# A change to a kernel

A Trainium2 kernel in raw Bass. Each change is traced through the code before it is run; then its result is given, and at the end why.

## The inputs

From the reference program:

~~~python
kernel_name = 'mk_adaln_d1_jaxref_r8_fc2da2'
_drawn_inputs = setup_inputs
def setup_inputs(seed: int=0):
    np.random.seed(seed)
    _w = jnp.asarray
    def _L0_attn_setup():
        import math
        import jax, jax.numpy as jnp
        import numpy as np
        N_HEADS = 16
        LOCAL_HEADS = 8
        GLOBAL_HEADS = N_HEADS - LOCAL_HEADS
        WINDOW = 32
        NEG_INF = -1e+30
        key = jax.random.key(seed)
        ks = jax.random.split(key, 6)
        B, S, E = (1, 512, 128)
        inp = {'hidden_states': jax.random.normal(ks[0], (B, S, E), dtype=jnp.float32), 'Wq': jax.random.normal(ks[1], (E, E), dtype=jnp.float32) * (1.0 / math.sqrt(E)), 'Wk': jax.random.normal(ks[2], (E, E), dtype=jnp.float32) * (1.0 / math.sqrt(E)), 'Wv': jax.random.normal(ks[3], (E, E), dtype=jnp.float32) * (1.0 / math.sqrt(E)), 'Wo': jax.random.normal(ks[4], (E, E), dtype=jnp.float32) * (1.0 / math.sqrt(E)), 'bo': jnp.zeros((E,), dtype=jnp.float32)}
        return inp
    _L0_attn_in = _L0_attn_setup()
    def _L0_ffn_setup():
        import jax, jax.numpy as jnp
        import numpy as np
        E = 16
        H = 128
        F = 256
        TOP_K = 1
        B, S = (2, 128)
        key = jax.random.key(seed)
        ks = jax.random.split(key, 7)
        s = 0.02
        return {'hidden_states': jax.random.normal(ks[0], (B, S, H), jnp.float32), 'w_router': jax.random.normal(ks[1], (E, H), jnp.float32) * s, 'gate_up_proj': jax.random.normal(ks[2], (E, H, 2 * F), jnp.float32) * s, 'down_proj': jax.random.normal(ks[3], (E, F, H), jnp.float32) * s, 'w_gate': jax.random.normal(ks[4], (F, H), jnp.float32) * s, 'w_up': jax.random.normal(ks[5], (F, H), jnp.float32) * s, 'w_down': jax.random.normal(ks[6], (H, F), jnp.float32) * s}
    _L0_ffn_in = _L0_ffn_setup()
    _L0_c = _w((lambda *s: np.random.randn(*s).astype(np.float32) * 0.05)(4, 128))
    _L0_wmod = _w((lambda *s: np.random.randn(*s).astype(np.float32) * 0.05)(128, 6 * 128) * 128 ** (-0.5))
    _d = {'L0_attn_hidden_states': _L0_attn_in['hidden_states'], 'L0_attn_Wq': _L0_attn_in['Wq'], 'L0_attn_Wk': _L0_attn_in['Wk'], 'L0_attn_Wv': _L0_attn_in['Wv'], 'L0_attn_Wo': _L0_attn_in['Wo'], 'L0_attn_bo': _L0_attn_in['bo'], 'L0_ffn_w_router': _L0_ffn_in['w_router'], 'L0_ffn_gate_up_proj': _L0_ffn_in['gate_up_proj'], 'L0_ffn_down_proj': _L0_ffn_in['down_proj'], 'L0_ffn_w_gate': _L0_ffn_in['w_gate'], 'L0_ffn_w_up': _L0_ffn_in['w_up'], 'L0_ffn_w_down': _L0_ffn_in['w_down'], 'L0_c': _L0_c, 'L0_wmod': _L0_wmod}
    _x0 = _d['L0_attn_hidden_states']
    _d['L0_attn_hidden_states'] = jax.random.normal(jax.random.fold_in(jax.random.key(seed), 1), (4, 1024, 128), dtype=_x0.dtype)
    del _x0
    return _d
def setup_inputs(seed=0):
    import zlib
    import numpy as np
    out = dict(_drawn_inputs(seed))
    spreads = {'L0_attn_bo': (0.0, 0.324)}
    factors = {'L0_ffn_w_router': 8.0,
     'L0_ffn_gate_up_proj': 8.0,
     'L0_ffn_down_proj': 8.0,
     'L0_ffn_w_gate': 8.0,
     'L0_ffn_w_up': 8.0,
     'L0_ffn_w_down': 8.0}
    for name, (base, spread) in spreads.items():
        noise = np.random.default_rng([zlib.crc32(name.encode()), seed]).standard_normal(out[name].shape)
        drawn = base * np.exp(spread * noise) if base else spread * noise
        out[name] = jnp.asarray(drawn.astype(out[name].dtype))
    for name, factor in factors.items():
        out[name] = (out[name] * factor).astype(out[name].dtype)
    return out
~~~

## The kernel

This version passes the check below. Parts that the changes do not touch are left out, as marked.

~~~python
from contextlib import ExitStack
import concourse.bass as bass
from concourse import mybir
F32 = mybir.dt.float32
BF16 = mybir.dt.bfloat16
I32 = mybir.dt.int32
ALU = mybir.AluOpType
ACT = mybir.ActivationFunctionType
AX = mybir.AxisListType
P = 128
B, S, E = 4, 1024, 128
TPB = S // P
NT = B * TPB
H, D, WINDOW = 16, 8, 32
SCALE = D ** -0.5
NEG = -1e30
EPS = 1e-5
NE, F = 16, 256
NPART = 3
KS = NPART * NPART * D
KM = KS + NPART
# ... lines 22 to 27 stand in the diff
REGION = B * S + P
RW = E + 1
HALF = 512
def adaln_kernel(nc, x, wqT, wkT, wvT, woT, bo, wrT, gate_up, down, wgT, wuT, wdT, cT, wmod, out):
    ctx = ExitStack()
    with ctx:
        def sb(name, shape, dt=F32):
            return ctx.enter_context(nc.sbuf_tensor(name, shape, dt))
        def sem(name):
            return ctx.enter_context(nc.semaphore(name))
        psum = ctx.enter_context(nc.psum_tensor("psum", [P, 8, HALF], F32))
        q_parts_d = nc.dram_tensor("q_parts_d", [H, NPART, D, B * S], BF16, kind="Internal").ap()
        k_parts_d = nc.dram_tensor("k_parts_d", [H, NPART, D, B * S], BF16, kind="Internal").ap()
        v_d = nc.dram_tensor("v_d", [B, P, TPB * H * VW], F32, kind="Internal").ap()
        x_sb = sb("x_sb", [P, NT, E])
        ident = sb("ident", [P, P])
        identb = sb("identb", [P, P], BF16)
        mask_qk = sb("mask_qk", [P, P], BF16)
        mask_kq = sb("mask_kq", [P, P], BF16)
        mask_lq = sb("mask_lq", [P, TPB, 2 * WINDOW], BF16)
        mask_lk = sb("mask_lk", [P, 2, BAND], BF16)
        mod_cols = sb("mod_cols", [P, 4, B])
        mod_rows = sb("mod_rows", [P, B, 4, E])
        attn_sb = sb("attn_sb", [P, NT, E])
# ... lines 52 to 80 stand in the diff
    ve = part(TPB)
    rstd = part(TPB)
    xn = part(TPB * E).rearrange("p (t e) -> p t e", t=TPB)
    hT = part(S)
    mod_b = part(2)
# ... lines 86 to 138 stand in the diff
                               pattern=[[1, P]], channel_multiplier=-1).then_inc(s_const, 1)
            pool.wait_ge(s_const, 4)
            for j in range(P // WINDOW):
                rows = mask_lq[j * WINDOW:(j + 1) * WINDOW]
                pool.affine_select(out=rows, in_=rows, compare_op=ALU.is_ge, fill=NEG, base=0,
                                   pattern=[[0, TPB], [1, 2 * WINDOW]], channel_multiplier=-1).then_inc(s_const, 1)
                pool.wait_ge(s_const, 5 + 2 * j)
                pool.affine_select(out=rows, in_=rows, compare_op=ALU.is_ge, fill=NEG, base=WINDOW,
                                   pattern=[[0, TPB], [-1, 2 * WINDOW]], channel_multiplier=1).then_inc(s_const, 1)
                pool.wait_ge(s_const, 6 + 2 * j)
            pool.affine_select(out=mask_lk[:, :, :], in_=mask_lk[:, :, :], compare_op=ALU.is_ge, fill=NEG, base=0,
                               pattern=[[0, 2], [1, BAND]], channel_multiplier=-1).then_inc(s_const, 1)
            pool.wait_ge(s_const, 13)
# ... lines 152 to 291 stand in the diff
                for c in range(2):
                    for t in range(4):
# ... lines 294 to 299 stand in the diff
    ([(2, 0, 384, 0)], (2, 1, 1)),
    ([(3, 0, 512, 0)], (3, 1, 1)),
    ([(4, 0, 512, 0)], (4, 1, 1)),
    ([(5, 0, 512, 0)], (5, 1, 1)),
    ([(6, 0, 512, 0)], (6, 1, 1)),
    ([(7, 0, 512, 0)], (7, 1, 1)),
# ... lines 306 to 308 left out
G, L = 0, 1
# ... lines 310 to 315 left out
def slot_steps(with_next):
    steps = []
    for kb in range(TPB):
        for part in range(4 if kb < 4 else 2):
# ... lines 320 to 343 left out
    for i, step in enumerate(steps):
        mixed.append(step)
        spent += cost(step)
        while ahead and (spent >= each or i >= spread):
            mixed.append(ahead.pop(0))
            spent -= each
        if step == ("weigh_l", 5):
            mixed.append(("turn_m", G))
# ... lines 352 to 358 stand in the diff
        at[0] += n
# ... lines 360 to 367 stand in the diff
    maxima = [part(4 * 12).rearrange("p (h n) -> p h n", h=4) for _ in (G, L)]
    left = [part(4 * TPB).rearrange("p (h t) -> p h t", h=4) for _ in (G, L)]
    m_parts = [part(NPART * 4 * TPB // 2).bitcast(BF16).rearrange("p (i h t) -> p i h t", i=NPART, h=4) for _ in (G, L)]
# ... lines 371 to 377 stand in the diff
    s_weigh = sem("weighed")
    s_out_free = sem("outputs_copied")
    s_max = [sem("global_maxima_ready"), sem("local_maxima_ready")]
    s_pairs = sem("maxima_paired")
    s_zero = sem("zeros_made")
    s_split = sem("maxima_split_steps")
# ... lines 384 to 396 left out
    with nc.Block() as block:
        @block.sync
        def _(sp):
            def load(b, u, quad):
                h0, to = 4 * (u + NU * quad), slice(4 * quad, 4 * quad + 4)
                cols = bass.ds(b * S, S)
                def parts(of, i0, i1):
                    return of[h0:h0 + 4, i0:i1, :, cols].rearrange("h i d s -> (i d) h s")
                for r in range(NPART):
                    row = r * NPART * D
                    sp.dma_start(q_rep[u][row:row + NPART * D, to, :], parts(q_parts_d, 0, NPART)).then_inc(s_load[u][quad], 16)
                    cut = row + (NPART - r) * D
                    sp.dma_start(k_rep[u][row:cut, to, :], parts(k_parts_d, r, NPART)).then_inc(s_load[u][quad], 16)
                    if r:
                        sp.dma_start(k_rep[u][cut:row + NPART * D, to, :], parts(k_parts_d, 0, r)).then_inc(s_load[u][quad], 16)
                vals = v_d[bass.ds(b, 1)].rearrange("o p (t h w) -> (o p) t h w", t=TPB, h=H)
                sp.dma_start(v_u[u][:, :, to, :], vals[:, :, h0:h0 + 4, :]).then_inc(s_load[u][quad], 16)
            def rows(u, quad, unit):
                sp.wait_ge(s_mrows[quad], unit + 1)
                for i in range(NPART):
# ... lines 417 to 427 stand in the diff
            sp.wait_ge(s_zero, 3)
            sp.dma_start(sorted_d[NE * REGION:, :].rearrange("(r p) e -> p r e", p=P),
                         dense_w["blank"][:, NE:2 * NE, :]).then_inc(s_blank, 16)
            def slot(b, u, s, more):
                rows(u, L, s)
                if not isinstance(b, int):
                    sp.wait_ge(s_weigh, s * STEPS + TPB + 2)
                    load(b + 1, u, G)
                if more:
                    rows(1 - u, G, s + 1)
                if not isinstance(b, int):
# ... lines 439 to 442 left out
            for quad in (G, L):
                sp.wait_ge(s_m[quad], B * NU * ROWS + 16 * quad)
        @block.gpsimd
        def _(pool):
            def split(quad, unit):
                pool.wait_ge(s_max[quad], unit + 1)
                m = maxima[quad][:, :, 0:TPB]
                n = unit * 8 + quad * 4
                pool.tensor_tensor(m_parts[quad][:, 0], zero, m, ALU.subtract).then_inc(s_split, 1)
                pool.wait_ge(s_split, n + 1)
                pool.tensor_tensor(left[quad], m, m_parts[quad][:, 0], ALU.add).then_inc(s_split, 1)
                pool.wait_ge(s_split, n + 2)
                pool.tensor_tensor(m_parts[quad][:, 1], zero, left[quad], ALU.subtract).then_inc(s_split, 1)
                pool.wait_ge(s_split, n + 3)
                pool.tensor_tensor(left[quad], left[quad], m_parts[quad][:, 1], ALU.add).then_inc(s_split, 1)
                pool.wait_ge(s_split, n + 4)
                pool.tensor_tensor(m_parts[quad][:, 2], zero, left[quad], ALU.subtract).then_inc(s_mparts[quad], 1)
            pool.memset(zero, 0.0).then_inc(s_zero, 1)
            pool.memset(dense_w["blank"][:, :, 0:E], 0.0).then_inc(s_zero, 1)
# ... lines 462 to 470 stand in the diff
                                   ALU.mult).then_inc(s_dense_steps, 1)
                pool.tensor_tensor(dense_w["wd_gated"][:, b], dense_w["wd"][:, :, :],
                                   mod_rows[:, b, 3:4, :].broadcast_to([P, 2, E]), ALU.mult).then_inc(s_dense_steps, 1)
        @block.scalar
        def _(act):
            act.sem_inc(s_exp, 2)
            act.sem_inc(s_out_free, 1)
            def slot(b, u, s, more):
                n = r = turned = 0
                for step in slot_steps(more):
# ... lines 481 to 483 left out
                    elif step[0] in ("score_g", "score_l"):
# ... lines 485 to 488 left out
                        first = step[0] == "score_l" or step[2] == 0
# ... lines 490 to 494 left out
                        elif step[1] < 4:
                            cols = S - step[1] * P
                            dst = to[:, step[2], 0:cols]
                            src = psum[:, bank:bank + 2, :].rearrange("p a q -> p (a q)")[:, 0:cols]
                        else:
                            cols = S - step[1] * P
                            dst = to[:, 2 * step[2]:2 * step[2] + 2, 0:cols]
                            src = psum[:, bank:bank + 2, 0:cols]
                        act.activation(dst, src, ACT.Exp).then_inc(s_exp, 1)
                        n += 1
                    elif step[0] == "out":
                        act.wait_ge(s_weigh, s * STEPS + (step[1] + 1) * TPB + 2)
                        act.wait_ge(s_ring, RING_A + s * RING + turned)
                        act.activation(o_sb, psum[:, 6:8, :].rearrange("p a q -> p (a q)"), ACT.Copy).then_inc(s_out_free, 1)
            over_slots(act, slot)
# ... lines 510 to 517 stand in the diff
                bank = psum[:, 4 + pair]
                dve.wait_ge(s_ring, n + 1)
                if kind == "max_g":
                    _, h, i = step
                    pieces, (first, by, count) = MAX_BANKS[i]
                    cols = pieces[0][2]
                    dve.tensor_reduce(maxima[G][:, h, first:first + by * (count - 1) + 1:by],
                                      bank[:, 0:count * cols].rearrange("p (c k) -> p c k", c=count), AX.X,
# ... lines 526 to 530 left out
                elif kind == "turn_m":
                    quad = step[1]
                    if s is not None:
                        dve.wait_ge(s_m[quad], (s + 1) * ROWS if quad == G else s * ROWS + 16)
                    dve.tensor_copy(m_rows[quad][0:96, :], bank.bitcast(BF16)[0:96, 0:P]).then_inc(s_mrows[quad], 1)
                    dve.wait_ge(s_mrows[quad], 1 if s is None else s + 2 - quad)
                    dve.sem_inc(s_ring_free, 1)
            def after(step, n):
                if step == ("max_g", 3, len(MAX_BANKS) - 1):
                    dve.wait_ge(s_ring_free, n + 3)
                    m = maxima[G]
                    dve.tensor_tensor(m[:, :, 4:8], m[:, :, 4:8], m[:, :, 8:12], ALU.max).then_inc(s_max[G], 1)
                elif step == ("max_l", 3):
                    dve.wait_ge(s_ring_free, n + 3)
                    dve.sem_inc(s_max[L], 1)
# ... lines 546 to 548 left out
            def slot(b, u, s, more):
                n = 0
                for step in slot_steps(more):
# ... lines 552 to 555 left out
                    elif step[0] == "turn_o":
                        _, quad, c = step
# ... lines 558 to 570 left out
        def _(pe):
# ... lines 572 to 574 left out
            def run(step, u, batch, unit, n, pair):
# ... lines 576 to 578 left out
                if step == ("max_l", 0):
                    pe.wait_ge(s_load[u][L], (batch + 1) * LOADS)
                if kind == "turn_m":
                    quad = step[1]
                    pe.wait_ge(s_mparts[quad], unit + 1)
                    bank = ring_bank(n, pair)
                    pe.transpose(bank.bitcast(BF16)[0:96, 0:P], m_parts[quad].rearrange("p i h t -> p (i h t)"),
                                 identb[:, :]).then_inc(s_ring, 1)
# ... lines 587 to 597 left out
                else:
                    _, h = step
                    pe.matmul(bank, identb[:, :], mask_lq[:, :, :].rearrange("p t k -> p (t k)"), start=True, stop=False,
                              skip_group_check=True)
                    for t in range(TPB):
                        for j in range(P // WINDOW):
                            q0 = t * P + j * WINDOW
                            k0 = max(q0 - WINDOW, 0)
                            c0 = t * 2 * WINDOW + k0 - (q0 - WINDOW)
                            cols = q0 + WINDOW - k0
                            mm = pe.matmul(bank[j * WINDOW:(j + 1) * WINDOW, c0:c0 + cols],
                                           q_rep[u][0:KS, 4 + h, q0:q0 + WINDOW], k_rep[u][0:KS, 4 + h, k0:k0 + cols],
# ... lines 610 to 616 stand in the diff
                n = r = 0
                for step in slot_steps(more):
                    kind = step[0]
                    if kind == "score_g":
                        _, kb, i = step
                        if kb == 0 and i == 0:
                            pe.wait_ge(s_m[G], (s + 1) * ROWS)
                        pe.wait_ge(s_exp, s * SCORES + n + 1)
                        cols = S - kb * P
                        for h in ([i] if kb < 4 else [2 * i, 2 * i + 1]):
                            for c0 in range(0, cols, HALF):
# ... lines 628 to 636 left out
                    elif kind == "score_l":
                        kt = step[1]
                        if kt == 0:
                            pe.wait_ge(s_m[L], (s + 1) * ROWS + 16)
# ... lines 641 to 668 left out
                    elif kind == "weigh_l":
# ... lines 670 to 674 left out
                        for half in range(2):
# ... lines 676 to 678 left out
                            first = kt == 0 or (half == 1 and kt == 3)
# ... lines 680 to 684 left out
                    elif kind == "turn_o":
                        _, quad, c = step
# ... lines 687 to 698 left out
def feed_forward(nc, sem, psum, work, x_sb, attn_sb, ident, mod_cols, mod_rows, dense_w, gate_up, down,
                 sorted_d, expert_d, out):
    at = [0]
    def part(n, dt=F32):
        a = work[:, at[0]:at[0] + n]
        at[0] += n
        return a
# ... lines 706 to 710 left out
    at[0] = behind
    tables(nc, sem, dense_w, sorted_d, free_row, expert, tile_row, part)
    at[0] = behind
    experts(nc, sem, psum, ident, sorted_d, expert_d, w_all, expert, tile_row, part)
    combine(nc, sem, x_sb, attn_sb, mod_rows, expert_d, out)
def dense(nc, sem, psum, x_sb, attn_sb, ident, mod_cols, mod_rows, dense_w, gate_up, down, sorted_d, w_all, free_row, part):
    wr, wg, wu = dense_w["wr"][:, :], dense_w["wg"][:, :], dense_w["wu"][:, :]
    wo_gated, wd_gated = dense_w["wo_gated"], dense_w["wd_gated"]
    stage, attnT, xn, h2T = part(HALF), part(HALF), part(HALF), part(HALF)
    silu = part(2 * HALF).rearrange("p (c s) -> p c s", c=2)
    act_s = part(2 * HALF).rearrange("p (c s) -> p c s", c=2)
    stats = part(4 * 6).rearrange("p (t s) -> p t s", t=4)
    mv = part(4 * 2).rearrange("p (t s) -> p t s", t=4)
    half_neg, ve, rstd, mod_b = part(4), part(4), part(4), part(2)
# ... lines 725 to 731 left out
    before, ones = part(P // 2).bitcast(BF16), part(P // 2).bitcast(BF16)
# ... lines 733 to 735 left out
    s_c = sem("dense_constants_made")
    s_stage, s_aT, s_attnT, s_y = sem("attn_staged"), sem("attn_turned"), sem("attnT_ready"), sem("attn_projected")
    s_x2 = sem("x2_ready")
    s_stat, s_aggr, s_ve, s_rstd, s_xn = (sem("stats2_done"), sem("aggr2_done"), sem("ve2_done"), sem("rstd2_done"),
                                          sem("xn2_done"))
    s_modb, s_row = sem("mod2_copied"), sem("scale_row_copied")
    s_xT, s_h2T, s_h2m, s_h2 = sem("xn2_turned"), sem("h2T_ready"), sem("h2_scaled"), sem("h2_ready")
    s_log = sem("logits_summed")
    s_gate, s_up, s_silu, s_act = sem("gate_ready"), sem("up_ready"), sem("silu_ready"), sem("act_ready")
# ... lines 745 to 747 left out
    s_rows, s_pos, s_free = sem("rows_scaled"), sem("places_ready"), sem("row_buffers_free")
# ... lines 749 to 786 left out
            def norm(b, c, more):
                n, _, _ = half(b, c, more)
                pool.wait_ge(s_ve, n + 1)
                pool.tensor_tensor(rstd, ve, half_neg, ALU.pow).then_inc(s_rstd, 1)
# ... lines 791 to 800 left out
            def step(b, c):
                n, _, _ = half(b, c)
                pool.wait_ge(s_pos, n + 1)
                pool.sem_inc(s_begun, 1)
                for t in range(4):
                    pool.indirect_dma_start(sorted_d[:, :], bass.IndirectOffsetOnAxis(ap=pos[c][:, t:t + 1], axis=0),
                                            rows[c][:, t, :], None).then_inc(s_scat[c], 16)
                if exists(b, c, 2):
                    norm(b, c, 2)
                pool.wait_ge(s_scat[c], b * 64 + 64)
                pool.sem_inc(s_free, 1)
                if exists(b, c, 2):
                    pool.wait_ge(s_h2, n + 2)
                    scale(b, c, 2)
# ... lines 815 to 828 left out
            def modulate(b, c, more):
                n, b2, _ = half(b, c, more)
                act.wait_ge(s_xT, n + 1)
                act.wait_ge(s_modb, b2 + 1)
                if not isinstance(n, int) or n > 0:
                    act.wait_ge(s_up, n)
                act.activation(h2T, psum[:, 2, :], ACT.Identity, scale=mod_b[:, 1:2], bias=mod_b[:, 0:1])\
                    .then_inc(s_h2T, 1)
# ... lines 837 to 863 left out
            def copy_mod(b):
                dve.tensor_copy(mod_b, mod_cols[:, 2:4, bass.ds(b, 1)].rearrange("p j o -> p (j o)")).then_inc(s_modb, 1)
# ... lines 866 to 883 left out
            def norm(b, c, more):
                n, b2, c2 = half(b, c, more)
                dve.wait_ge(s_rstd, n + 1)
                if not isinstance(n, int) or n > 0:
                    dve.wait_ge(s_xT, n)
                    dve.wait_ge(s_h2m, n)
                for t in range(4):
                    st = dve.tensor_scalar(xn[:, t * E:(t + 1) * E],
                                           x_sb[:, bass.ds(b2 * TPB + 4 * c2 + t, 1), :].rearrange("p o e -> p (o e)"),
                                           mv[:, t, 0:1], rstd[:, t:t + 1], ALU.subtract, ALU.mult)
                st.then_inc(s_xn, 1)
# ... lines 895 to 1037 left out
    s_c, s_v, s_free, s_tail = sem("table_constants"), sem("table_steps"), sem("free_rows_ready"), sem("tails_blank")
# ... lines 1039 to 1088 left out
    s_turn, s_hT, s_w = sem("rows_turned"), sem("rowsT_ready"), sem("expert_weights_copied")
# ... lines 1090 to 1116 left out
            def load(i, c):
                row = sp.value_load(tile_row[0:1, bass.ds(i * 8 + c, 1)], min_val=0, max_val=NE * REGION + NE * P - P)
                sp.dma_start(h_in[c % 8], sorted_d[bass.ds(row, P), :]).then_inc(s_in[c % 8], 16)
# ... lines 1120 to 1127 left out
            def step(i, c):
                wait(pool, s_yout, i, 8, c + 1)
                pool.sem_inc(s_told, 1)
                pool.indirect_dma_start(expert_d[:, :],
                                        bass.IndirectOffsetOnAxis(ap=h_in[c % 8][:, E:E + 1].bitcast(I32), axis=0),
                                        y_out[c % 4], None).then_inc(s_back[c % 4], 16)
# ... lines 1134 to 1138 left out
            def turn(i, c):
                if exists(i, c):
                    wait(act, s_turn, i, 8, c + 1)
                    wait(act, s_gu, i, 8, c - 3)
                    act.activation(h_inT[c % 4], psum[:, c % 2, 0:P], ACT.Copy).then_inc(s_hT, 1)
# ... lines 1144 to 1152 left out
            def step(i, c):
                turn(i, c + 3)
                silu(i, c + 1)
                copy_out(i, c)
# ... lines 1157 to 1172 left out
            def step(i, c):
                copy_weights(i, c + 3)
                mult(i, c + 1)
# ... lines 1176 to 1181 left out
            def turn(i, c):
                if exists(i, c):
                    wait(pe, s_in[c % 8], i, 16, (c // 8) * 16 + 16)
                    wait(pe, s_hT, i, 8, c - 1)
                    pe.transpose(psum[:, c % 2, 0:P], h_in[c % 8][:, 0:E], ident[:, :]).then_inc(s_turn, 1)
# ... lines 1187 to 1202 left out
            def step(i, c):
                turn(i, c + 3)
                gate_up(i, c + 1)
                down(i, c)
# ... lines 1207 to 1233 left out
def kernel(L0_attn_hidden_states, L0_attn_Wq, L0_attn_Wk, L0_attn_Wv, L0_attn_Wo, L0_attn_bo, L0_ffn_w_router,
# ... lines 1235 to 1248 left out
    for name, a in given:
        a = np.ascontiguousarray(a)
        arrays[f"{name}_dram"] = a
        args.append(nc.dram_tensor(f"{name}_dram", a.shape, mb.dt.from_np(a.dtype), kind="ExternalInput").ap())
# ... lines 1253 to 1256 left out
~~~

## The check

Each version is built for the chip and then run in the instruction-level simulator with its race detector on. The run must end, and the outputs must be finite and agree with the reference within bounds. A version can fail by a data race, a semaphore race, a deadlock, NaN or inf, wrong values, a read of memory that it has not written, or a refusal by the build. The simulator fills memory that was never written with NaN and refuses most reads of bytes that still belong to an earlier tile.

## Change 1, to the kernel above

~~~diff
--- before.py
+++ after.py
@@ -22,6 +22,7 @@
 VW = D + 1
 UH = 8
 NU = 2
+UNIT = UH * S + TPB * UH * VW
 BAND = P + WINDOW
 ET = NT + NE
 WE = 2 * F + 2 * E
@@ -52,29 +53,31 @@
         dense_w = dict(wo=sb("wo", [P, E]), wr=sb("wr", [P, NE]), wg=sb("wg", [P, F]), wu=sb("wu", [P, F]),
                        wd=sb("wd", [P, 2, E]), wo_gated=sb("wo_gated", [P, B, E]),
                        wd_gated=sb("wd_gated", [P, B, 2, E]), blank=sb("blank", [P, 2 * NE, RW]))
+        bo_sb = sb("bo_sb", [P, E])
         work = sb("work", [P, 29000])
         sorted_d = nc.dram_tensor("sorted_d", [NE * REGION + NE * P, RW], F32, kind="Internal").ap()
         expert_d = nc.dram_tensor("expert_d", [(NT + 2 * NE) * P, E], F32, kind="Internal").ap()
-        setup(nc, sem, psum, work, x, x_sb, wqT, wkT, wvT, bo, cT, wmod, ident, identb, mask_qk, mask_kq,
+        setup(nc, sem, psum, work, x, x_sb, wqT, wkT, wvT, bo, bo_sb, cT, wmod, ident, identb, mask_qk, mask_kq,
               mask_lq, mask_lk, mod_cols, mod_rows, q_parts_d, k_parts_d, v_d)
         attention(nc, sem, psum, work, attn_sb, ident, identb, mask_qk, mask_kq, mask_lq, mask_lk, q_parts_d,
-                  k_parts_d, v_d, mod_rows, dense_w, woT, wrT, wgT, wuT, wdT, sorted_d)
+                  k_parts_d, v_d, x_sb, bo_sb, mod_rows, dense_w, woT, wrT, wgT, wuT, wdT, sorted_d)
         feed_forward(nc, sem, psum, work, x_sb, attn_sb, ident, mod_cols, mod_rows, dense_w, gate_up, down,
                      sorted_d, expert_d, out)
-def setup(nc, sem, psum, work, x, x_sb, wqT, wkT, wvT, bo, cT, wmod, ident, identb, mask_qk, mask_kq,
+def q_of(work, u):
+    return work[:, u * UNIT:u * UNIT + UH * S // 2].bitcast(BF16)
+def k_of(work, u):
+    return work[:, u * UNIT + UH * S // 2:u * UNIT + UH * S].bitcast(BF16)
+def setup(nc, sem, psum, work, x, x_sb, wqT, wkT, wvT, bo, bo_sb, cT, wmod, ident, identb, mask_qk, mask_kq,
           mask_lq, mask_lk, mod_cols, mod_rows, q_parts_d, k_parts_d, v_d):
-    at = [0]
+    at = [UNIT * NU]
     def part(n, dt=F32):
         a = work[:, at[0]:at[0] + n]
         at[0] += n
         return a
     wq_sb, wk_sb, wv_sb = part(E), part(E), part(E)
     wmod_sb = part(6 * E)
-    bo_sb = part(E)
     c_sb, c_exp, c_silu = part(B), part(B), part(B)
     c_bc = part(B * P).rearrange("p (b m) -> p b m", b=B)
-    sign = part(B * E).rearrange("p (b m) -> p b m", b=B)
-    size = part(B * E).rearrange("p (b m) -> p b m", b=B)
     stats = part(TPB * 6).rearrange("p (t s) -> p t s", t=TPB)
     mv = part(TPB * 2).rearrange("p (t s) -> p t s", t=TPB)
     half_neg = part(TPB)
@@ -86,53 +89,79 @@
     rest = part(2 * S).rearrange("p (w s) -> p w s", w=2)
     q_parts = part(2 * NPART * S // 2).bitcast(BF16).rearrange("p (w i s) -> p w i s", w=2, i=NPART)
     v_sb = part(TPB * H * VW).rearrange("p (t h w) -> p t h w", t=TPB, h=H)
-    s_wm, s_w, s_x, s_bo = sem("modulation_weights_in"), sem("projection_weights_in"), sem("x_in"), sem("bo_in")
-    s_const, s_zero = sem("constants_made"), sem("constants_zeroed")
+    ones_of = [k_of(work, u) for u in range(NU)]
+    s_wm, s_w, s_x0, s_x, s_bo = (sem("modulation_weights_in"), sem("projection_weights_in"), sem("first_x_in"),
+                                  sem("other_x_in"), sem("bo_in"))
+    s_const, s_zero, s_ones = sem("constants_made"), sem("constants_zeroed"), sem("rows_of_ones_set")
     s_cexp, s_c, s_cols, s_rows, s_rowsb = (sem("c_exp_done"), sem("c_steps"), sem("mod_cols_summed"),
                                             sem("mod_rows_summed"), sem("mod_rows_copied"))
-    s_mod, s_gate = sem("mod_steps"), sem("gates_done")
-    s_bo_added = sem("bo_added")
+    s_mod = sem("mod_steps")
     s_ln, s_stat, s_ve, s_rstd, s_xn = sem("ln_steps"), sem("stats_done"), sem("ve_done"), sem("rstd_done"), sem("xn_done")
     s_xT, s_hT, s_modb = sem("x_transposed"), sem("hT_done"), sem("mod_b_copied")
     s_proj, s_p1, s_rest, s_p2, s_parts = (sem("projected"), sem("first_part_done"), sem("rest_done"),
                                            sem("second_part_done"), sem("parts_done"))
     s_vproj, s_v = sem("v_projected"), sem("v_copied")
-    s_stored = sem("parts_stored")
+    s_stored = [sem("q_parts_stored"), sem("k_parts_stored")]
+    s_vstored = sem("v_stored")
     s_half = sem("constants_half")
-    STORES = 16 * (2 * NPART + 1)
+    def halves(w):
+        return [(w * 2 + c, slice(c * HALF, (c + 1) * HALF)) for c in range(2)]
+    def over_batches(eng, step):
+        with eng.Fori(0, B - 1) as b:
+            step(b)
+        step(B - 1)
+    def follows(b):
+        return not isinstance(b, int) or b < B - 1
     with nc.Block() as block:
         @block.sync
         def _(sp):
-            sp.sem_inc(s_stored, 16)
+            for s in (*s_stored, s_vstored):
+                sp.sem_inc(s, 16)
+            xv = x.rearrange("b (t p) e -> b p t e", p=P)
+            sp.dma_start(x_sb[:, 0:TPB, :], xv[0]).then_inc(s_x0, 16)
             sp.dma_start(c_sb, cT).then_inc(s_wm, 16)
             sp.dma_start(wmod_sb, wmod).then_inc(s_wm, 16)
-            xv = x.rearrange("b (t p) e -> b p t e", p=P)
-            for b in range(B):
+            for b in range(1, B):
                 sp.dma_start(x_sb[:, b * TPB:(b + 1) * TPB, :], xv[b]).then_inc(s_x, 16)
             with sp.Fori(0, B) as b:
-                sp.wait_ge(s_parts, b * 4 + 4)
                 cols = bass.ds(b * S, S)
-                for i in range(NPART):
-                    sp.dma_start(q_parts_d[:, i, :, cols], q_parts[:, 0, i]).then_inc(s_stored, 16)
-                    sp.dma_start(k_parts_d[:, i, :, cols], q_parts[:, 1, i]).then_inc(s_stored, 16)
+                for w, parts_d in enumerate((q_parts_d, k_parts_d)):
+                    sp.wait_ge(s_parts, b * 4 + 2 * w + 2)
+                    for i in range(NPART):
+                        sp.dma_start(parts_d[:, i, :, cols], q_parts[:, w, i]).then_inc(s_stored[w], 16)
                 sp.wait_ge(s_v, b * 2 + 4)
                 sp.dma_start(v_d[bass.ds(b, 1)].rearrange("o p n -> (o p) n"),
-                             v_sb.rearrange("p t h w -> p (t h w)")).then_inc(s_stored, 16)
-            sp.wait_ge(s_stored, B * STORES + 16)
+                             v_sb.rearrange("p t h w -> p (t h w)")).then_inc(s_vstored, 16)
+            for w in range(2):
+                sp.wait_ge(s_stored[w], B * 16 * NPART + 16)
+            sp.wait_ge(s_vstored, B * 16 + 16)
         @block.gpsimd
         def _(pool):
-            pool.dma_start(bo_sb, bo.partition_broadcast(P)).then_inc(s_bo, 16)
+            pool.memset(half_neg, -0.5).then_inc(s_half, 1)
             pool.memset(ident[:, :], 0.0).then_inc(s_zero, 1)
+            pool.wait_ge(s_zero, 1)
+            pool.affine_select(out=ident[:, :], in_=ident[:, :], compare_op=ALU.not_equal, fill=1.0, base=0,
+                               pattern=[[-1, P]], channel_multiplier=1).then_inc(s_const, 1)
+            pool.wait_ge(s_half, 1)
+            def norm(b):
+                pool.wait_ge(s_ve, b + 1)
+                pool.tensor_tensor(rstd, ve, half_neg, ALU.pow).then_inc(s_rstd, 1)
+            norm(0)
+            with pool.Fori(0, B - 1) as b:
+                norm(b + 1)
+            pool.dma_start(bo_sb[:, :], bo.partition_broadcast(P)).then_inc(s_bo, 16)
+            pool.wait_ge(s_rstd, B)
+            for u in range(NU):
+                pool.memset(ones_of[u][64:96, :], 1.0).then_inc(s_ones, 1)
+            pool.wait_ge(s_ones, NU)
             pool.memset(identb[:, :], 0.0).then_inc(s_zero, 1)
             pool.memset(mask_qk[:, :], 0.0).then_inc(s_zero, 1)
             pool.memset(mask_kq[:, :], 0.0).then_inc(s_zero, 1)
             pool.memset(mask_lq[:, :, :], 0.0).then_inc(s_zero, 1)
             pool.memset(mask_lk[:, :, :], 0.0).then_inc(s_zero, 1)
-            pool.memset(half_neg, -0.5).then_inc(s_half, 1)
             pool.wait_ge(s_zero, 6)
-            for m in (ident, identb):
-                pool.affine_select(out=m[:, :], in_=m[:, :], compare_op=ALU.not_equal, fill=1.0, base=0,
-                                   pattern=[[-1, P]], channel_multiplier=1).then_inc(s_const, 1)
+            pool.affine_select(out=identb[:, :], in_=identb[:, :], compare_op=ALU.not_equal, fill=1.0, base=0,
+                               pattern=[[-1, P]], channel_multiplier=1).then_inc(s_const, 1)
             pool.affine_select(out=mask_qk[:, :], in_=mask_qk[:, :], compare_op=ALU.is_ge, fill=NEG, base=0,
                                pattern=[[-1, P]], channel_multiplier=1).then_inc(s_const, 1)
             pool.affine_select(out=mask_kq[:, :], in_=mask_kq[:, :], compare_op=ALU.is_ge, fill=NEG, base=0,
@@ -152,140 +181,144 @@
             pool.affine_select(out=mask_lk[:, :, :], in_=mask_lk[:, :, :], compare_op=ALU.is_ge, fill=NEG, base=WINDOW,
                                pattern=[[0, 2], [-1, BAND]], channel_multiplier=1).then_inc(s_const, 1)
             pool.memset(mask_lq[0:WINDOW, 0, 0:WINDOW], NEG).then_inc(s_const, 1)
-            pool.wait_ge(s_half, 1)
-            with pool.Fori(0, B) as b:
-                pool.wait_ge(s_ve, b + 1)
-                pool.tensor_tensor(rstd, ve, half_neg, ALU.pow).then_inc(s_rstd, 1)
             pool.wait_ge(s_bo, 16)
-            pool.wait_ge(s_gate, 2)
-            pool.wait_ge(s_xn, B)
-            for b in range(B):
-                pool.tensor_tensor(size[:, b, :], mod_rows[:, b, 0, :], bo_sb, ALU.mult).then_inc(s_bo_added, 1)
-            pool.wait_ge(s_bo_added, B)
-            for b in range(B):
-                xb = x_sb[:, b * TPB:(b + 1) * TPB, :]
-                pool.tensor_tensor(xb, xb, size[:, b, :].unsqueeze(1).broadcast_to([P, TPB, E]),
-                                   ALU.add).then_inc(s_bo_added, 1)
         @block.scalar
         def _(act):
-            act.sem_inc(s_hT, 2)
             act.sem_inc(s_v, 2)
             act.dma_start(wq_sb, wqT).then_inc(s_w, 16)
             act.dma_start(wk_sb, wkT).then_inc(s_w, 16)
             act.dma_start(wv_sb, wvT).then_inc(s_w, 16)
             act.wait_ge(s_wm, 32)
             act.activation(c_exp, c_sb, ACT.Exp, scale=-1.0).then_inc(s_cexp, 1)
-            for b in range(B):
-                act.wait_ge(s_rows, b + 1)
-                act.activation(mod_rows[:, b], psum[:, b, :].rearrange("p (j e) -> p j e", j=4),
-                               ACT.Copy).then_inc(s_rowsb, 1)
-            with act.Fori(0, B) as b:
+            def modulate(b):
                 act.wait_ge(s_modb, b + 1)
+                if not isinstance(b, int) or b > 0:
+                    act.wait_ge(s_vproj, b * 2)
                 for c in range(2):
                     act.wait_ge(s_xT, b * 2 + c + 1)
-                    if c == 0:
-                        act.wait_ge(s_vproj, b * 2 + 2)
                     act.activation(hT[:, c * HALF:(c + 1) * HALF], psum[:, c, :], ACT.Identity,
                                    scale=mod_b[:, 1:2], bias=mod_b[:, 0:1]).then_inc(s_hT, 1)
-                for w in range(2):
-                    if w == 0:
-                        act.wait_ge(s_stored, b * STORES + 16)
-                    for c in range(2):
-                        act.wait_ge(s_proj, b * 4 + w * 2 + c + 1)
-                        act.activation(q_parts[:, w, 0, c * HALF:(c + 1) * HALF], psum[:, 2 + 2 * w + c, :], ACT.Copy,
+            modulate(0)
+            def step(b):
+                def first(w):
+                    act.wait_ge(s_stored[w], b * 16 * NPART + 16)
+                    for n, cols in halves(w):
+                        act.wait_ge(s_proj, b * 4 + n + 1)
+                        act.activation(q_parts[:, w, 0, cols], psum[:, 2 + n, :], ACT.Copy,
                                        scale=SCALE if w == 0 else 1.0).then_inc(s_p1, 1)
+                def second(w):
+                    for n, cols in halves(w):
+                        act.wait_ge(s_rest, b * 4 + n + 5)
+                        act.activation(q_parts[:, w, 1, cols], rest[:, w, cols], ACT.Copy).then_inc(s_p2, 1)
+                first(0)
+                first(1)
+                second(0)
+                act.wait_ge(s_vstored, b * 16 + 16)
                 for c in range(2):
-                    act.wait_ge(s_vproj, b * 2 + c + 3)
+                    act.wait_ge(s_vproj, b * 2 + c + 1)
                     act.activation(v_sb[:, c * 4:(c + 1) * 4, :, 0:D],
                                    psum[:, 6 + c, :].rearrange("p (t h d) -> p t h d", t=4, h=H),
                                    ACT.Copy).then_inc(s_v, 1)
+                if follows(b):
+                    modulate(b + 1)
+                second(1)
+            over_batches(act, step)
+            for b in range(B):
+                act.wait_ge(s_rows, b + 1)
+                act.activation(mod_rows[:, b], psum[:, b % 2, :].rearrange("p (j e) -> p j e", j=4),
+                               ACT.Copy).then_inc(s_rowsb, 1)
         @block.vector
         def _(dve):
             dve.sem_inc(s_rest, 4)
-            dve.memset(v_sb, 1.0).then_inc(s_c, 1)
+            def statistics(b):
+                for t in range(TPB):
+                    dve.bn_stats(stats[:, t, :], x_sb[:, bass.ds(b * TPB + t, 1), :].rearrange("p o e -> p (o e)"))\
+                        .then_inc(s_stat, 1)
+                dve.wait_ge(s_stat, b * TPB + TPB)
+                dve.tensor_copy(ve, stats[:, :, 0]).then_inc(s_ln, 1)
+                for t in range(TPB):
+                    dve.bn_aggr(mv[:, t, :], stats[:, t, :]).then_inc(s_ln, 1)
+                dve.wait_ge(s_ln, b * (TPB + 1) + TPB + 1)
+                dve.tensor_scalar(ve, mv[:, :, 1], EPS, None, ALU.add).then_inc(s_ve, 1)
+            def norm(b):
+                dve.wait_ge(s_rstd, b + 1)
+                if not isinstance(b, int) or b > 0:
+                    dve.wait_ge(s_xT, b * 2)
+                for t in range(TPB):
+                    n = dve.tensor_scalar(xn[:, t, :], x_sb[:, bass.ds(b * TPB + t, 1), :].rearrange("p o e -> p (o e)"),
+                                          mv[:, t, 0:1], rstd[:, t:t + 1], ALU.subtract, ALU.mult)
+                n.then_inc(s_xn, 1)
+            def copy_mod(b):
+                dve.tensor_copy(mod_b, mod_cols[:, 0:2, bass.ds(b, 1)].rearrange("p j o -> p (j o)")).then_inc(s_modb, 1)
+            dve.wait_ge(s_x0, 16)
+            statistics(0)
             dve.wait_ge(s_cexp, 1)
             dve.tensor_scalar(c_exp, c_exp, 1.0, None, ALU.add).then_inc(s_c, 1)
+            dve.wait_ge(s_c, 1)
+            dve.reciprocal(c_exp, c_exp).then_inc(s_c, 1)
             dve.wait_ge(s_c, 2)
-            dve.reciprocal(c_exp, c_exp).then_inc(s_c, 1)
+            dve.tensor_tensor(c_silu, c_exp, c_sb, ALU.mult).then_inc(s_c, 1)
             dve.wait_ge(s_c, 3)
-            dve.tensor_tensor(c_silu, c_exp, c_sb, ALU.mult).then_inc(s_c, 1)
-            dve.wait_ge(s_c, 4)
             dve.tensor_copy(c_bc, c_silu.unsqueeze(2).broadcast_to([P, B, P])).then_inc(s_c, 1)
             dve.wait_ge(s_cols, 1)
             dve.tensor_copy(mod_cols[:, :, :], psum[:, 4, 0:4 * B].rearrange("p (j b) -> p j b", j=4)).then_inc(s_mod, 1)
             dve.wait_ge(s_mod, 1)
             for j in (1, 3):
                 dve.tensor_scalar(mod_cols[:, j, :], mod_cols[:, j, :], 1.0, None, ALU.add).then_inc(s_mod, 1)
+            dve.wait_ge(s_mod, 3)
+            copy_mod(0)
+            norm(0)
+            dve.memset(v_sb[:, :, :, D:VW], 1.0)
+            dve.wait_ge(s_x, 16 * (B - 1))
+            def step(b):
+                def rest_of(n, w, cols):
+                    dve.wait_ge(s_p1, b * 4 + n + 1)
+                    dve.scalar_tensor_tensor(out=rest[:, w, cols], in0=psum[:, 2 + n, :],
+                                             scalar=SCALE if w == 0 else 1.0, in1=q_parts[:, w, 0, cols],
+                                             op0=ALU.mult, op1=ALU.subtract).then_inc(s_rest, 1)
+                def third(n, w, cols):
+                    dve.wait_ge(s_p2, b * 4 + n + 1)
+                    dve.tensor_tensor(q_parts[:, w, 2, cols], rest[:, w, cols], q_parts[:, w, 1, cols],
+                                      ALU.subtract).then_inc(s_parts, 1)
+                if follows(b):
+                    dve.wait_ge(s_hT, b * 2 + 2)
+                    copy_mod(b + 1)
+                    statistics(b + 1)
+                for n, cols in halves(0):
+                    rest_of(n, 0, cols)
+                if follows(b):
+                    norm(b + 1)
+                for n, cols in halves(1):
+                    rest_of(n, 1, cols)
+                for w in range(2):
+                    for n, cols in halves(w):
+                        third(n, w, cols)
+            over_batches(dve, step)
             dve.wait_ge(s_rowsb, B)
             dve.tensor_scalar(mod_rows[:, :, 2, :], mod_rows[:, :, 2, :], 1.0, None, ALU.add).then_inc(s_mod, 1)
-            n = 4
-            for j in (0, 3):
-                g = mod_rows[:, :, j, :]
-                dve.tensor_scalar(sign, g, 0.0, 2.0, ALU.is_ge, ALU.mult).then_inc(s_mod, 1)
-                dve.wait_ge(s_mod, n + 1)
-                dve.tensor_scalar(sign, sign, 1.0, None, ALU.subtract).then_inc(s_mod, 1)
-                dve.wait_ge(s_mod, n + 2)
-                dve.tensor_tensor(size, g, sign, ALU.mult).then_inc(s_mod, 1)
-                dve.wait_ge(s_mod, n + 3)
-                n += 3
-                dve.scalar_tensor_tensor(out=g, in0=size, scalar=0.25, in1=sign, op0=ALU.max,
-                                         op1=ALU.mult).then_inc(s_gate, 1)
-                dve.wait_ge(s_gate, 1 if j == 0 else 2)
-            with dve.Fori(0, B) as b:
-                dve.wait_ge(s_x, B * 16)
-                for t in range(TPB):
-                    dve.bn_stats(stats[:, t, :], x_sb[:, bass.ds(b * TPB + t, 1), :].rearrange("p o e -> p (o e)")).then_inc(s_stat, 1)
-                dve.wait_ge(s_hT, b * 2 + 2)
-                dve.wait_ge(s_stat, b * TPB + TPB)
-                dve.tensor_copy(mod_b, mod_cols[:, 0:2, bass.ds(b, 1)].rearrange("p j o -> p (j o)")).then_inc(s_modb, 1)
-                for t in range(TPB):
-                    dve.bn_aggr(mv[:, t, :], stats[:, t, :]).then_inc(s_ln, 1)
-                dve.wait_ge(s_ln, b * TPB + TPB)
-                dve.tensor_scalar(ve, mv[:, :, 1], EPS, None, ALU.add).then_inc(s_ve, 1)
-                dve.wait_ge(s_rstd, b + 1)
-                for t in range(TPB):
-                    n = dve.tensor_scalar(xn[:, t, :], x_sb[:, bass.ds(b * TPB + t, 1), :].rearrange("p o e -> p (o e)"),
-                                          mv[:, t, 0:1], rstd[:, t:t + 1], ALU.subtract, ALU.mult)
-                n.then_inc(s_xn, 1)
-                for w in range(2):
-                    for c in range(2):
-                        n = w * 2 + c
-                        cols = slice(c * HALF, (c + 1) * HALF)
-                        dve.wait_ge(s_p1, b * 4 + n + 1)
-                        dve.scalar_tensor_tensor(out=rest[:, w, cols], in0=psum[:, 2 + n, :],
-                                                 scalar=SCALE if w == 0 else 1.0, in1=q_parts[:, w, 0, cols],
-                                                 op0=ALU.mult, op1=ALU.subtract).then_inc(s_rest, 1)
-                        dve.wait_ge(s_rest, b * 4 + n + 5)
-                        dve.tensor_copy(q_parts[:, w, 1, cols], rest[:, w, cols]).then_inc(s_p2, 1)
-                        dve.wait_ge(s_p2, b * 4 + n + 1)
-                        dve.tensor_tensor(q_parts[:, w, 2, cols], rest[:, w, cols], q_parts[:, w, 1, cols],
-                                          ALU.subtract).then_inc(s_parts, 1)
         @block.tensor
         def _(pe):
-            pe.sem_inc(s_vproj, 2)
             pe.wait_ge(s_wm, 32)
-            pe.wait_ge(s_c, 4)
+            pe.wait_ge(s_c, 3)
             for n, j in enumerate((0, 1, 3, 4)):
                 mm = pe.matmul(psum[:, 4, n * B:(n + 1) * B], wmod_sb[:, j * E:(j + 1) * E], c_silu, start=True, stop=True)
             mm.then_inc(s_cols, 1)
-            pe.wait_ge(s_c, 5)
-            for b in range(B):
-                pe.matmul(psum[:, b, :], c_bc[:, b, :], wmod_sb[:, 2 * E:6 * E], start=True, stop=True).then_inc(s_rows, 1)
-            pe.wait_ge(s_const, 1)
-            pe.wait_ge(s_w, 48)
-            pe.wait_ge(s_rowsb, B)
-            pe.wait_ge(s_mod, 1)
-            with pe.Fori(0, B) as b:
+            def turn(b):
                 pe.wait_ge(s_xn, b + 1)
                 for c in range(2):
                     for t in range(4):
                         mm = pe.transpose(psum[:, c, t * P:(t + 1) * P], xn[:, c * 4 + t, :], ident[:, :])
                     mm.then_inc(s_xT, 1)
+            pe.wait_ge(s_const, 1)
+            turn(0)
+            pe.wait_ge(s_w, 48)
+            pe.wait_ge(s_mod, 1)
+            def step(b):
                 for w, wt in enumerate((wq_sb, wk_sb)):
                     for c in range(2):
                         if w == 0:
-                            pe.wait_ge(s_hT, b * 2 + c + 3)
-                        pe.wait_ge(s_rest, b * 4 + 4)
+                            pe.wait_ge(s_hT, b * 2 + c + 1)
+                        pe.wait_ge(s_rest, b * 4 + 2 * w + c + 1)
                         pe.matmul(psum[:, 2 + 2 * w + c, :], wt, hT[:, c * HALF:(c + 1) * HALF],
                                   start=True, stop=True).then_inc(s_proj, 1)
                 pe.wait_ge(s_v, b * 2 + 2)
@@ -294,6 +327,15 @@
                         mm = pe.matmul(psum[:, 6 + c, t * P:(t + 1) * P], hT[:, (c * 4 + t) * P:(c * 4 + t + 1) * P],
                                        wv_sb, start=True, stop=True)
                     mm.then_inc(s_vproj, 1)
+                if follows(b):
+                    turn(b + 1)
+            over_batches(pe, step)
+            pe.wait_ge(s_c, 4)
+            pe.wait_ge(s_hT, 2 * B)
+            for b in range(B):
+                if b > 1:
+                    pe.wait_ge(s_rowsb, b - 1)
+                pe.matmul(psum[:, b % 2, :], c_bc[:, b, :], wmod_sb[:, 2 * E:6 * E], start=True, stop=True).then_inc(s_rows, 1)
 MAX_BANKS = [
     ([(0, 0, 128, 0), (4, 512, 128, 128)], (0, 8, 2)),
     ([(1, 0, 256, 0), (5, 512, 256, 256)], (1, 8, 2)),
@@ -352,7 +394,7 @@
     assert not ahead
     return mixed + MAXIMA_L[:1] + last[:2] + MAXIMA_L[1:] + last[2:]
 def attention(nc, sem, psum, work, attn_sb, ident, identb, mask_qk, mask_kq, mask_lq, mask_lk, q_parts_d,
-              k_parts_d, v_d, mod_rows, dense_w, woT, wrT, wgT, wuT, wdT, sorted_d):
+              k_parts_d, v_d, x_sb, bo_sb, mod_rows, dense_w, woT, wrT, wgT, wuT, wdT, sorted_d):
     at = [0]
     def part(n, dt=F32):
         a = work[:, at[0]:at[0] + n]
@@ -360,8 +402,9 @@
         return a
     q_rep, k_rep, v_u = [], [], []
     for u in range(NU):
-        q_rep.append(part(UH * S // 2).bitcast(BF16).rearrange("p (h s) -> p h s", h=UH))
-        k_rep.append(part(UH * S // 2).bitcast(BF16).rearrange("p (h s) -> p h s", h=UH))
+        q_rep.append(q_of(work, u).rearrange("p (h s) -> p h s", h=UH))
+        k_rep.append(k_of(work, u).rearrange("p (h s) -> p h s", h=UH))
+        part(UH * S)
         v_u.append(part(TPB * UH * VW).rearrange("p (t h w) -> p t h w", t=TPB, h=UH))
     probs = [part(4 * S).rearrange("p (h s) -> p h s", h=4) for _ in range(2)]
     o_sb = part(S)
@@ -371,7 +414,10 @@
     zero = part(4 * TPB).rearrange("p (h t) -> p h t", h=4)
     m_rows = [part(P // 2).bitcast(BF16) for _ in (G, L)]
     inv = [part(16).rearrange("p (t h) -> p t h", t=4) for _ in range(2)]
+    sign = part(B * E).rearrange("p (b m) -> p b m", b=B)
+    size = part(B * E).rearrange("p (b m) -> p b m", b=B)
     s_init = sem("attention_memory_set")
+    s_gates = sem("gate_steps")
     s_load = [[sem(f"unit{u}_global_heads_in"), sem(f"unit{u}_local_heads_in")] for u in range(NU)]
     s_score, s_exp = sem("scores_ready"), sem("score_buffers_free")
     s_ring, s_ring_free = sem("ring_filled"), sem("ring_banks_free")
@@ -417,11 +463,11 @@
                     sp.dma_start(q_rep[u][KS + i:KS + i + 1, 4 * quad:4 * quad + 4, :],
                                  m_rows[quad][i * 4 * TPB:(i + 1) * 4 * TPB, :]).then_inc(s_m[quad], 16)
             sp.sem_inc(s_m[L], 16)
-            sp.wait_ge(s_init, 3)
-            for u in range(NU):
-                for quad in (G, L):
-                    load(0, u, quad)
+            load(0, 0, G)
+            load(0, 0, L)
+            load(0, 1, G)
             rows(0, G, 0)
+            load(0, 1, L)
             for name, w in (("wo", woT), ("wr", wrT), ("wg", wgT), ("wu", wuT)):
                 sp.dma_start(dense_w[name][:, :], w).then_inc(s_dense_w, 16)
             sp.dma_start(dense_w["wd"][:, :, :], wdT.rearrange("(c p) e -> p c e", p=P)).then_inc(s_dense_w, 16)
@@ -462,9 +508,28 @@
             pool.iota(dense_w["blank"][:, :, E:E + 1].bitcast(I32), pattern=[[P, 2 * NE], [0, 1]], base=NT * P,
                       channel_multiplier=1).then_inc(s_zero, 1)
             pool.wait_ge(s_zero, 3)
-            with pool.Fori(0, B * NU) as unit:
-                split(G, unit)
-                split(L, unit)
+            split(G, 0)
+            split(L, 0)
+            for j in (0, 3):
+                g = mod_rows[:, :, j, :]
+                for i, (out, a, b, op) in enumerate(((sign, g, 0.0, ALU.is_ge), (sign, sign, 2.0, ALU.mult),
+                                                     (sign, sign, 1.0, ALU.subtract), (size, g, sign, ALU.mult),
+                                                     (size, size, 0.25, ALU.max), (g, size, sign, ALU.mult))):
+                    if isinstance(b, float):
+                        pool.tensor_scalar(out, a, b, None, op).then_inc(s_gates, 1)
+                    else:
+                        pool.tensor_tensor(out, a, b, op).then_inc(s_gates, 1)
+                    pool.wait_ge(s_gates, (0 if j == 0 else 6) + i + 1)
+            for b in range(B):
+                pool.tensor_tensor(size[:, b, :], mod_rows[:, b, 0, :], bo_sb[:, :], ALU.mult).then_inc(s_gates, 1)
+            pool.wait_ge(s_gates, 12 + B)
+            for b in range(B):
+                xb = x_sb[:, b * TPB:(b + 1) * TPB, :]
+                pool.tensor_tensor(xb, xb, size[:, b, :].unsqueeze(1).broadcast_to([P, TPB, E]),
+                                   ALU.add).then_inc(s_gates, 1)
+            with pool.Fori(0, B * NU - 1) as unit:
+                split(G, unit + 1)
+                split(L, unit + 1)
             pool.wait_ge(s_dense_w, 80)
             for b in range(B):
                 pool.tensor_tensor(dense_w["wo_gated"][:, b], dense_w["wo"][:, :], mod_rows[:, b, 0, :],
@@ -510,8 +575,6 @@
         @block.vector
         def _(dve):
             dve.memset(psum[:, 6:8, :], 0.0).then_inc(s_init, 1)
-            for u in range(NU):
-                dve.memset(k_rep[u][64:96, :, :], 1.0).then_inc(s_init, 1)
             dve.sem_inc(s_ring_free, 2)
             def run(step, s, n, pair):
                 kind = step[0]
@@ -610,7 +673,7 @@
                                            start=False, stop=True, skip_group_check=True)
                 mm.then_inc(s_ring, 1)
             pe.sem_inc(s_weigh, 2)
-            pe.wait_ge(s_init, 3)
+            pe.wait_ge(s_init, 1)
             for n, step in enumerate(MAXIMA_G + MAXIMA_L + [("turn_m", G)]):
                 run(step, 0, 0, 0, n, n % 2)
             def slot(b, u, s, more):
~~~

### Trace

1. The hunks in order.
 - Constants: `UNIT` = 8·1024 + 8·8·9 = 8768 words.
 - Allocation: persistent `bo_sb`; new arguments to `setup` and `attention`; `q_of`/`k_of`.
 - `setup` buffers start at `UNIT * NU`; `sign` and `size` leave it.
 - Sync: `s_x0`/`s_x` split; `s_stored` becomes two semaphores plus `s_vstored`.
 - Pool: ident first, `norm` peeled, rows of ones in `k_of`, masks later; bo addition removed.
 - ScalarE, VectorE, TensorE: batches pipelined, offsets of `s_hT` and `s_vproj` removed, mod_rows matmuls moved last onto banks 0-1.
 - Attention: `sign`, `size`, `s_gates`; loads reordered without the `s_init` wait; gates and bo addition on Pool; `s_init` target 3 becomes 1.

2. Space. `setup` starts at 17536. Its parts are 384+768+12+512+48+16+24+1024+1024+2+2048+3072+1152 = 10086 words, ending at 27622. Attention: 17536+8192+1024+96+64+96+32+128+32 = 27200, plus 1024 for `sign` and `size`, is 28224. Both are below 29000. `bo_sb` adds 512 bytes; the printed tensors total about 187 KB against 208 KiB. In attention, `part(UH * S)` skips the 8192 words of q and k, so `v_u[u]` sits at u·8768+8192 and the next u begins at 8768, matching `q_of`.

3. Are the ones in `k_rep` in place before use? Pool does `pool.memset(ones_of[u][64:96, :], 1.0)` and `pool.wait_ge(s_ones, NU)` inside setup. That region, words 0..17535, holds no setup buffer. Attention loads then overwrite partitions 0..71 (KS = 72), leaving ones at 72..74. The old `s_init` wait ordered memset before load; now the end of setup's block, behind Pool's own wait, does. `s_init` gets one increment, and the PE wait asks for 1.

4. Pool counts. `s_zero`: ident 1, then five memsets, wait 6. `s_const`: ident 1, identb 2, qk 3, kq 4, and the context wait is 4. PE's `pe.wait_ge(s_const, 1)` therefore means ident itself. `s_half` is waited before the first pow.

5. LayerNorm chain. `s_stat` gains 8 per batch; `s_ln` gains 1+8 = 9, wait `b * (TPB + 1) + TPB + 1` = 9, 18, 27, 36. Could `statistics(1)` overwrite `ve`, `mv` or let Pool overwrite `rstd` while batch 0 reads them? In step 0 VectorE first waits `s_hT` ≥ 2, which follows both transposes of batch 0, which follow `s_xn` 1. `norm(0)` had itself waited `s_rstd` 1, so Pool had read `ve`. The dummy copy into `ve` is separated from its second write by the `s_ln` wait. Closed by the `s_hT` wait. `s_x` ≥ 48 precedes the other batches' reads.

6. `xn`, `mod_b`, `hT` and banks 0-1. `norm(b+1)` waits `s_xT` ≥ 2(b+1), the transposes of batch b. `copy_mod(b+1)` is behind `s_hT` ≥ 2b+2. `turn(b+1)` writes banks 0-1 after PE has waited `s_hT` to 2b+2 in its own step. `modulate(b+1)` waits `s_vproj` ≥ 2(b+1), so every matmul on hT of batch b is done. With both offsets gone, the targets 2b+c+1 match real increments.

7. Banks 2-5. PE waits `s_rest` ≥ 4b+n+1 with 4 preset: at b=0 free, at b=1 5..8, exactly `rest_of` n of batch 0, which itself waited `s_p1`, ScalarE's read of that bank. At b=3, n=3: 16, i.e. 12 real increments. Bank 4 also held the mod columns; `s_mod` ≥ 1 precedes the first projection. Banks 6-7 keep the preset 2 of `s_v`.

8. Parts. `second` waits 4b+n+5, the real increment n of that batch. `third` waits `s_p2`, so both `rest` and part 1 have landed, and the next `rest_of` cannot beat ScalarE's read. Stores of q wait 4b+2, of k 4b+4; ScalarE's `first(w)` waits 48b+16, all three earlier stores plus the preset. These are full totals, as the Trainium skill's DMA page demands, because an intermediate value says nothing about which bytes landed.

9. `dve.memset(v_sb[:, :, :, D:VW], 1.0)` carries no increment. Who orders it? It precedes `rest_of` on VectorE, whose queue the Trainium skill's PSUM page calls strict FIFO, and the semaphored instructions after it include `s_parts`, which sync waits for before storing v. ScalarE writes 0:D, disjoint bytes, after waiting `s_rest` 5. No conflicting access is left unordered.

10. Does the pipeline deadlock? Middle trip b=1.
 - VectorE waits `s_hT` 4, given by `modulate(1)` in ScalarE's step 0; that needs `norm(1)`, placed before `rest_of` n=2,3 and needing only `s_rstd` 2 and `s_xT` 2.
 - ScalarE runs `first(0)`, `first(1)`, `second(0)`, fed by PE and `rest_of` n=0,1, with `first(w)` also waiting `s_stored[w]` 64, the stores of batch 0; v projections need hT and `s_v` 4, from step 0.
 - `modulate(2)` needs `turn(2)`, which needs `norm(2)`, before which stand the `s_hT` wait, `copy_mod(2)`, `statistics(2)` and `rest_of` 0,1.
 - `second(1)` feeds `third` for k, issued last.
 Last trip b=3 skips norm, turn and modulate on all engines alike; totals are `s_xn` 4, `s_hT` 8, `s_rstd` 4. No cycle.

11. Mod rows. PE waits `s_c` 4 (`c_bc`) and `s_hT` 8, so banks 0-1 are free; b=2 waits `s_rowsb` 1, b=3 waits 2. ScalarE's copies come after its loop. `s_c` now starts without the v memset: 1, 2, 3, 4, and `c_silu` is 3, matching PE.

12. Gates on Pool. Six steps each for j=0 and j=3, waited at 1..6 and 7..12: ±1 sign, absolute value, max with 0.25, sign restored, the old arithmetic. All operands are SBUF. Products with `bo_sb` follow 12, x additions follow 16; `wo_gated` and `wd_gated` follow on Pool. `bo_sb` was waited by `s_bo` in setup. The names `out`, `a`, `b` are rebound only inside Pool's function, where printed later code rebinds `b` itself. x_sb is no longer being normalised, since setup has ended; printed attention lines touch it nowhere else. `split` covers unit 0, then 1..7.

13. Loads. `rows(0, G, 0)` waits `s_mrows[G]`, which needs both quads of u=0, loaded ahead. Unit 1's L load after it is needed only later. Each has its own `s_load`.

14. Weighing. No count, buffer or bank came out unprotected. The riskiest new access is the early rewriting of `mv`, `ve` and `rstd` for the next batch, closed by `dve.wait_ge(s_hT, b * 2 + 2)`. The residual risk is a left-out line using `s_init` or Pool's comparison operand being refused. The forecast is a pass.

Verdict before the run: it passes the check (chance of passing: 85 in 100).

### Result

The version passed the check.

## Why change 1 passed

A near version failed with a data race:

~~~text
RaceCondition: Serialization hazard (Pool instruction with Q7 core 4 writing SBUF partitions 64-79 then Pool instruction with Q7 core 0 writing SBUF partitions 64-79): the earlier instruction is Pool instruction #12 and engine Pool is only synchronized with Pool instructions through #11 when the current instruction issues; two Q7 cores both reading, or both writing, the same 16 SBUF partitions at the same time can corrupt data and hang the Pool engine (seen on trn2 hardware). Make the Pool engine wait for the earlier instruction's completion before it issues the current one.
Earlier instruction:
[cut]
~~~

From that version to this one:

~~~diff
--- before.py
+++ after.py
@@ -151,6 +151,8 @@
                 norm(b + 1)
             pool.dma_start(bo_sb[:, :], bo.partition_broadcast(P)).then_inc(s_bo, 16)
+            pool.wait_ge(s_rstd, B)
             for u in range(NU):
                 pool.memset(ones_of[u][64:96, :], 1.0).then_inc(s_ones, 1)
+            pool.wait_ge(s_ones, NU)
             pool.memset(identb[:, :], 0.0).then_inc(s_zero, 1)
             pool.memset(mask_qk[:, :], 0.0).then_inc(s_zero, 1)
~~~

The easiest place to break was Pool's new stretch in setup. `pool.memset(ones_of[u][64:96, :], 1.0)` starts at partition 64. The Q7 cores are counted from the operand's start partition, so core 0 serves partitions 64-79 there, while in a Pool instruction starting at partition 0 those partitions belong to core 4. On both sides stand full-height instructions: the `rstd` pow before, `pool.memset(identb[:, :], 0.0)` after.

The rule comes from the message: two Q7 cores writing the same 16 partitions at the same time can corrupt data and hang the Pool engine, so Pool must wait for the earlier completion. The GPSIMD page agrees that consecutive Pool instructions are no barrier between cores. Different buffers do not help.

The near version lacks `pool.wait_ge(s_rstd, B)` and `pool.wait_ge(s_ones, NU)`. Its message has core 4 writing 64-79 and then core 0 writing 64-79, with Pool synchronized only through #11. That order, full-height first, fits the pow followed by the first memset of ones, the place of the first wait; the message is cut, so the pair is likely, not named. The second wait covers the reverse order, ones then `identb`; that wait alone removed was not run.

Before the change VectorE made these ones with `dve.memset(k_rep[u][64:96, :, :], 1.0)`, so Pool's cores were not involved.

On a chip. No chip run of this version is shown, and a pass in the simulator leaves that open.

The trace in hindsight. The forecast was right, but the deciding hazard was not tested. Step 3 quotes `pool.wait_ge(s_ones, NU)` and uses it only to order the ones before the loads; step 4 checks Pool's counts and leaves out `pool.wait_ge(s_rstd, B)`. Neither sets the start partition 64 against the neighbours. Step 14 names "the early rewriting of `mv`, `ve` and `rstd`" as the riskiest access; the near run failed on Pool's partition-64 memsets.

Step 14's doubts are settled for the build and simulator: left-out uses of `s_init` and Pool's comparison operand caused no failure. Step 12, "printed attention lines touch it nowhere else", speaks for the printed lines only, and the `s_init` count in step 3 rested partly on left-out lines.

To carry over. When a Pool instruction with a non-zero start partition is placed among full-height Pool instructions, check that Pool waits for completion on both sides of it, even where the buffers differ.
